# A change to a kernel

A Trainium2 kernel in raw Bass. Each change is traced through the code before it is run; then its result is given, and at the end why.

## The inputs

From the reference program:

~~~python
kernel_name = 'mk_gnn_preln_d1_gnn_r8_ca77dd'
_drawn_inputs = setup_inputs
def setup_inputs(seed: int=0):
    np.random.seed(seed)
    _w = jnp.asarray
    def _rec_inputs():
        import jax
        import jax.numpy as jnp
        _gk = jax.random.key(seed)
        x = -0.000202 + 1 * jax.random.normal(jax.random.fold_in(_gk, 1), (6250, 128), jnp.float32)
        src = jax.random.randint(jax.random.fold_in(_gk, 2), (200000,), 0, 6250, jnp.int32)
        dst = jnp.minimum((6250 * jax.random.uniform(jax.random.fold_in(_gk, 3), (200000,)) ** 2.0).astype(jnp.int32), 49999)
        _o = jnp.argsort(dst, stable=True)
        src = src[_o]
        dst = dst[_o]
        edge_attr_20 = jax.random.uniform(jax.random.fold_in(_gk, 11), (200000, 20), jnp.float32, 0.0, 1)
        edge_weight1 = jax.random.uniform(jax.random.fold_in(_gk, 13), (200000, 1), jnp.float32, 0.0, 1)
        return (x, src, dst, edge_attr_20, edge_weight1)
    x, src, dst, edge_attr_20, edge_weight1 = _rec_inputs()
    def _L0_gnn_setup():
        import jax, jax.numpy as jnp
        import numpy as np
        N_ATOMS = 6250
        N_PAIRS = 200000
        F = 128
        NF = 128
        RBF = 20
        LOG2 = float(np.log(2.0))
        def shifted_softplus(x):
            return jax.nn.softplus(x) - LOG2
        key = jax.random.key(seed)
        ks = jax.random.split(key, 12)
        inv = lambda n: 1.0 / np.sqrt(n)
        return {'atomic_embedding': jax.random.normal(ks[0], (N_ATOMS, F), jnp.float32), 'pair_indices': jax.random.randint(ks[1], (2, N_PAIRS), 0, N_ATOMS, jnp.int32), 'f_ij': jax.random.uniform(ks[2], (N_PAIRS, RBF), jnp.float32), 'f_ij_cutoff': jax.random.uniform(ks[3], (N_PAIRS, 1), jnp.float32), 'W_in': jax.random.normal(ks[4], (F, NF), jnp.float32) * inv(F), 'W_f1': jax.random.normal(ks[5], (RBF, NF), jnp.float32) * inv(RBF), 'b_f1': jnp.zeros((NF,), jnp.float32), 'W_f2': jax.random.normal(ks[6], (NF, NF), jnp.float32) * inv(NF), 'b_f2': jnp.zeros((NF,), jnp.float32), 'W_o1': jax.random.normal(ks[7], (NF, F), jnp.float32) * inv(NF), 'b_o1': jnp.zeros((F,), jnp.float32), 'W_o2': jax.random.normal(ks[8], (F, F), jnp.float32) * inv(F), 'b_o2': jnp.zeros((F,), jnp.float32)}
    _L0_gnn_all = _L0_gnn_setup()
    _L0_gnn_in = {k: v for k, v in _L0_gnn_all.items() if k in ('W_in', 'W_f1', 'b_f1', 'W_f2', 'b_f2', 'W_o1', 'b_o1', 'W_o2', 'b_o2')}
    del _L0_gnn_all
    return {'x': x, 'src': src, 'dst': dst, 'edge_attr_20': edge_attr_20, 'edge_weight1': edge_weight1, 'L0_gnn_W_in': _L0_gnn_in['W_in'], 'L0_gnn_W_f1': _L0_gnn_in['W_f1'], 'L0_gnn_b_f1': _L0_gnn_in['b_f1'], 'L0_gnn_W_f2': _L0_gnn_in['W_f2'], 'L0_gnn_b_f2': _L0_gnn_in['b_f2'], 'L0_gnn_W_o1': _L0_gnn_in['W_o1'], 'L0_gnn_b_o1': _L0_gnn_in['b_o1'], 'L0_gnn_W_o2': _L0_gnn_in['W_o2'], 'L0_gnn_b_o2': _L0_gnn_in['b_o2']}
def setup_inputs(seed=0):
    import zlib
    import numpy as np
    out = dict(_drawn_inputs(seed))
    spreads = {'L0_gnn_b_f1': (0.0, 0.1),
     'L0_gnn_b_f2': (0.0, 0.1),
     'L0_gnn_b_o1': (0.0, 0.1),
     'L0_gnn_b_o2': (0.0, 0.1)}
    factors = {}
    for name, (base, spread) in spreads.items():
        noise = np.random.default_rng([zlib.crc32(name.encode()), seed]).standard_normal(out[name].shape)
        drawn = base * np.exp(spread * noise) if base else spread * noise
        out[name] = jnp.asarray(drawn.astype(out[name].dtype))
    for name, factor in factors.items():
        out[name] = (out[name] * factor).astype(out[name].dtype)
    return out
~~~

## The kernel

This version passes the check below. Parts that the changes do not touch are left out, as marked.

~~~python
from contextlib import ExitStack
import math
import concourse.bass as bass
from concourse import mybir
P = 128
T = 4
CE = P * T
LAST_PEELED = 6
UNROLL = 4
def gnn_kernel(nc, x, src, dst, edge_attr, cutoff, W_in, W_f1, b_f1, W_f2, b_f2, W_o1, b_o1, W_o2, b_o2, out):
    fp32, bf16, i32, i16 = mybir.dt.float32, mybir.dt.bfloat16, mybir.dt.int32, mybir.dt.int16
    ALU, ACT, AX = mybir.AluOpType, mybir.ActivationFunctionType, mybir.AxisListType
    N, F = x.shape
    E, RBF = edge_attr.shape
    NCH = -(-E // CE)
    TAIL = E - CE
    REPEATED = (NCH - 1) * CE - TAIL
    assert N % P == 0 or -(-N // P) % 4 == 1
    assert REPEATED % T == 0 and REPEATED // T in (0, 32, 48, 64, 96) and F == P
    G = -(-NCH // P)
    rows_of = [min(P, NCH - g * P) for g in range(G)]
    NB = -(-N // P)
    NLAST = N - (NB - 1) * P
    NQ = -(-NB // 4)
    ACC_ROWS = -(-(N + P) // (10 * P)) * 10 * P
    LN2 = math.log(2.0)
    acc = [nc.dram_tensor(f"acc{t}", (ACC_ROWS, F), fp32, kind="Internal").ap() for t in range(T)]
    xw_parts = nc.dram_tensor("xw_parts", (N, 3 * F), bf16, kind="Internal").ap()
    src_rows = nc.dram_tensor("src_rows", (NCH, CE), i16, kind="Internal").ap()
    dst_rows = nc.dram_tensor("dst_rows", (NCH, CE), i16, kind="Internal").ap()
    ctx = ExitStack()
    with ctx:
        def sb(name, shape, dt=fp32):
            return ctx.enter_context(nc.sbuf_tensor(name, shape, dt))
        def pb(name, shape, dt=fp32):
            return ctx.enter_context(nc.psum_tensor(name, shape, dt))
        def sem(name):
            return ctx.enter_context(nc.semaphore(name))
        ident = sb("ident", [P, P])
        ones = sb("ones", [P, P])
# ... lines 41 to 45 left out
        spare_row = sb("spare_row", [P, 1])
        w_in = sb("w_in", [P, F])
        KA = T * RBF
        w_f1 = sb("w_f1", [KA + 1, T, F])
        w_f2 = sb("w_f2", [P, F])
        w_o1 = sb("w_o1", [P, F])
        w_o2 = sb("w_o2", [P, F])
# ... lines 53 to 60 left out
        ZB = 10
        assert ACC_ROWS // P % ZB == 0
        zeros = sb("zeros", [P, ZB * F])
# ... lines 64 to 68 left out
        EB = 4
        NPC = -(-NB // EB)
# ... lines 71 to 77 left out
        parts = shared_d[:, :].rearrange("p (h b k f) -> p h b k f", h=4, b=4, k=3)
        gathered = shared_d[:, :].rearrange("p (s t c) -> p s t c", s=4, t=T)
        chunk_i = shared_c[:, 0:2 * G * CE].bitcast(i32).rearrange("p (k g e) -> p k g e", k=2, g=G)
        chunk_f = shared_b[:, 0:3 * G * CE].rearrange("p (k g e) -> p k g e", k=3, g=G)
        shared_e = sb("shared_e", [P, max(G * CE, 2 * EB * F)])
        chunk_16 = shared_e[:, 0:G * CE].bitcast(i16).rearrange("p (k g e) -> p k g e", k=2, g=G)
# ... lines 84 to 86 left out
        diag = sb("diag", [P, G, 2, P])
        src_col = sb("src_col", [P, G * P, T])
        src_less_spare = sb("src_less_spare", [P, G * P, T])
        cut_col = sb("cut_col", [P, G * P, T])
        dst_col = sb("dst_col", [P, G * P, T], i32)
# ... lines 92 to 114 left out
        out_sb = shared_e[:, 0:2 * EB * F].rearrange("p (h b f) -> p h b f", h=2, b=EB)
        ps = [pb(f"ps{i}", [P, 512]) for i in range(8)]
        attrT_ps, hidden_ps = ps[0], ps[1]
        filter_ps, xg_ps, summed_ps = ps[2:4], ps[4:6], ps[6:8]
        s_xs = [sem(f"x_loaded{k}") for k in range(4)]
        s_w = sem("weights_loaded")
        s_chunks = [sem("src_loaded"), sem("dst_loaded"), sem("cutoff_loaded")]
        s_iota = sem("iota_done")
        s_const = sem("constants_ready")
        s_w1z = sem("w_f1_cleared")
        s_zero = sem("zeros_ready")
        s_accz = sem("accumulators_cleared")
        s_var = sem("variance_ready")
        s_std = sem("std_ready")
        s_chain = sem("dve_chain")
        s_norm = sem("normed_ready")
        s_tr = sem("hT_in_psum")
        s_hT = sem("hT_ready")
        s_xw = sem("xw_in_psum")
        s_hi = sem("xw_hi_ready")
        s_rest = sem("xw_rest_ready")
        s_mid = sem("xw_mid_ready")
        s_lo = sem("xw_lo_ready")
        s_parts = [sem(f"xw_parts_stored{k}") for k in range(4)]
        s_bias = sem("bias_sums_in_psum")
        s_biasr = sem("bias_rows_ready")
        s_ch16 = sem("chunk_rows_16_ready")
        s_rows = sem("chunk_rows_stored")
        s_chf = sem("chunk_rows_float_ready")
        s_colps = sem("columns_in_psum")
        s_col = sem("columns_ready")
        s_cut = sem("repeated_edges_cut")
        s_diag = sem("diagonals_ready")
        s_bps = sem("bases_in_psum")
# ... lines 149 to 193 left out
        s_res = sem("residual_ready")
        def quad(q):
            b = range(4 * q, min(4 * q + 4, NB))
            return b, (NLAST if b[-1] == NB - 1 and NLAST < P else P)
        def piece(q):
            return range(EB * q, min(EB * q + EB, NB))
        def stores_until(q_end, h):
            return len(range(h, q_end, 2))
        x_pieces = [range(k * NB // 4, (k + 1) * NB // 4) for k in range(4)]
        parts_stored = [len(range(h, NQ, 4)) for h in range(4)]
        ndma = sum(1 for g in range(G) if min(rows_of[g], NCH - 1 - g * P) > 0) + 1
        def steps(eng, step):
            turns = max(0, (NCH - 2 - LAST_PEELED) // UNROLL)
            for i in range(-2, LAST_PEELED):
                step(i, i % 4)
            if turns:
                with eng.Fori(0, turns) as turn:
                    for j in range(UNROLL):
                        step(turn * UNROLL + (LAST_PEELED + j), (LAST_PEELED + j) % 4)
            for i in range(LAST_PEELED + turns * UNROLL, NCH + 1):
                step(i, i % 4)
        def known(c):
            return type(c) is int
        def exists(c):
            return not known(c) or 0 <= c < NCH
        def after(eng, semaphore, c, per=1):
            if not known(c) or c >= 0:
                eng.wait_ge(semaphore, c * per + per)
        def after_slot(eng, semaphores, c, slot, dmas=1):
            if not known(c) or c >= 0:
                eng.wait_ge(semaphores[slot], (c - slot) * (4 * dmas) + 16 * dmas)
        def both_orders(eng, value_of, body):
            eng.wait_ge(s_flag, 1)
            flag = value_of()
            with eng.If(flag == 1):
                body(True)
            with eng.Else():
                body(False)
        block = ctx.enter_context(nc.Block())
        @block.sync
        def _(sp):
            for k, b in enumerate(x_pieces):
                whole = b if b[-1] < NB - 1 or NLAST == P else b[:-1]
                sp.dma_start(xs[:, whole[0]:whole[-1] + 1, :],
                             x[whole[0] * P:(whole[-1] + 1) * P, :].rearrange("(b p) f -> p b f", p=P)).then_inc(s_xs[k], 16)
                if len(whole) < len(b):
                    sp.dma_start(xs[0:NLAST, NB - 1, :], x[(NB - 1) * P:N, :]).then_inc(s_xs[k], 16)
            for k, a in ((1, dst), (0, src), (2, cutoff.rearrange("e o -> (e o)"))):
                tile = chunk_f if k == 2 else chunk_i
                for g in range(G):
                    r = min(rows_of[g], NCH - 1 - g * P)
                    if r > 0:
                        sp.dma_start(tile[0:r, k, g, :], a[g * P * CE:(g * P + r) * CE].rearrange("(c e) -> c e", e=CE)).then_inc(s_chunks[k], 16)
                r = (NCH - 1) % P
                sp.dma_start(tile[r:r + 1, k, G - 1, :], a[TAIL:E].rearrange("(c e) -> c e", e=CE)).then_inc(s_chunks[k], 16)
            for k, a in ((1, dst_rows), (0, src_rows)):
                sp.wait_ge(s_ch16, 2 - k)
                for g in range(G):
                    sp.dma_start(a[g * P:g * P + rows_of[g], :], chunk_16[0:rows_of[g], k, g, :]).then_inc(s_rows, 16)
            sp.wait_ge(s_rows, 16 * 2 * G)
            def loads(in_order):
                def step(i, m):
                    c, slot = i + 2, (m + 2) % 4
                    if not exists(c):
                        return
                    after(sp, s_aTp, c - 4)
                    if known(c) and c == NCH - 1:
                        rows = edge_attr[TAIL:E, :]
                    else:
                        rows = edge_attr[bass.ds(c * CE, CE), :]
                    sp.dma_start(attr[:, slot, :], rows.rearrange("(p t) k -> p (t k)", t=T)).then_inc(s_attr[slot], 16)
                    after(sp, s_first, c - 4)
                    sp.sem_inc(s_sp_go, 1)
                    sp.dma_start(src_b[:, slot, :], src_rows[bass.ds(c, 1), :].to_broadcast([P, CE])).then_inc(s_srcb[slot], 16)
                    if in_order:
                        after(sp, s_oh, c - 4)
                        sp.dma_start(dst_b[:, slot, :], dst_rows[bass.ds(c, 1), :].to_broadcast([P, CE])).then_inc(s_dstb[slot], 16)
                        base = sp.value_load(base_row[0:1, bass.ds(c, 1)], min_val=0, max_val=N - P)
                        after(sp, s_xgp, c - 4)
                        if known(c) and c == 0:
                            for h in range(4):
                                sp.wait_ge(s_parts[h], 16 * parts_stored[h])
                        sp.dma_start(xwin[:, slot, :], xw_parts[bass.ds(base, P), :]).then_inc(s_xwin[slot], 16)
                steps(sp, step)
            sp.wait_ge(s_base, 1)
            both_orders(sp, lambda: sp.value_load(in_order[0:1, 0:1], min_val=0, max_val=1), loads)
            for t in range(T):
                sp.wait_ge(s_scat[t], 16 * NCH)
            for q in range(NPC):
                b = piece(q)
                if q >= 4:
                    sp.wait_ge(s_add, q - 3)
                for t in range(T):
                    sp.dma_start(acc_sb[:, q % 4, t, 0:len(b) * F].rearrange("p (b f) -> p b f", f=F),
                                 acc[t][b[0] * P:(b[-1] + 1) * P, :].rearrange("(b p) f -> p b f", p=P)).then_inc(s_ald[q % 4], 16)
        @block.gpsimd
        def _(pool):
            nc.gpsimd.iota(column_no[:, :], [[1, P]], base=0, channel_multiplier=0,
                           allow_small_or_imprecise_dtypes=True).then_inc(s_iota, 1)
            nc.gpsimd.iota(row_no[:, :], [[0, 1]], base=0, channel_multiplier=1,
                           allow_small_or_imprecise_dtypes=True).then_inc(s_iota, 1)
            nc.gpsimd.memset(w_f1[:, :, :], 0.0).then_inc(s_w1z, 1)
            nc.gpsimd.memset(zeros[:, :], 0.0).then_inc(s_zero, 1)
            for k in (1, 0):
                pool.wait_ge(s_chunks[k], 16 * ndma)
                for g in range(G):
                    last = nc.gpsimd.tensor_copy(chunk_f[0:rows_of[g], k, g, :], chunk_i[0:rows_of[g], k, g, :])
                last.then_inc(s_chf, 1)
                for g in range(G):
                    last = nc.gpsimd.tensor_copy(chunk_16[0:rows_of[g], k, g, :].rearrange("c (t p) -> c p t", t=T),
                                                 chunk_i[0:rows_of[g], k, g, :].rearrange("c (p t) -> c p t", t=T))
                last.then_inc(s_ch16, 1)
            clears = [(t, k) for t in range(T) for k in range(ACC_ROWS // P // ZB)]
            pool.wait_ge(s_zero, 1)
            def clear():
                t, k = clears.pop(0)
                pool.dma_start(acc[t].rearrange("(k p r) f -> k p (r f)", p=P, r=ZB)[k], zeros[:, :]).then_inc(s_accz, 16)
            n_clears = len(clears)
            while len(clears) > NQ:
                clear()
            for q in range(NQ):
                blocks, last = quad(q)
                pool.wait_ge(s_lo, q + 1)
                if last == P:
                    pool.dma_start(xw_parts[4 * q * P:(4 * q + len(blocks)) * P, :].rearrange("(b p) c -> p b c", p=P),
                                   parts[:, q % 4, 0:len(blocks), :, :].rearrange("p b k f -> p b (k f)")).then_inc(s_parts[q % 4], 16)
                else:
                    pool.dma_start(xw_parts[blocks[-1] * P:N, :],
                                   parts[0:last, q % 4, 0, :, :].rearrange("p k f -> p (k f)")).then_inc(s_parts[q % 4], 16)
                if clears:
                    clear()
            while clears:
                clear()
            pool.wait_ge(s_accz, 16 * n_clears)
            for h in range(4):
                pool.wait_ge(s_parts[h], 16 * parts_stored[h])
            def scatters(in_order):
                def step(i, m):
                    c, slot = i + 1, (m + 1) % 4
                    if not in_order and exists(c):
                        after(pool, s_xgp, c - 4)
                        after(pool, s_dnow, c)
                        pool.sem_inc(s_go, 1)
                        for t in range(T):
                            nc.gpsimd.indirect_dma_start(
                                out=gathered[:, slot, t, :], out_offset=None, in_=xw_parts[:, :],
                                in_offset=bass.IndirectOffsetOnAxis(ap=dst_now[:, slot, t:t + 1], axis=0)).then_inc(s_gath[slot], 16)
                    c, slot = i - 1, (m - 1) % 4
                    if exists(c):
                        after(pool, s_idx, c)
                        after(pool, s_s, c)
                        for t in range(T):
                            after(pool, s_scat[t], c - 1, 16)
                            pool.sem_inc(s_go, 1)
                            nc.gpsimd.indirect_dma_start(
                                out=acc[t], out_offset=bass.IndirectOffsetOnAxis(ap=target[:, slot, t:t + 1], axis=0),
                                in_=summed[:, slot, t * F:(t + 1) * F], in_offset=None,
                                compute_op=ALU.add).then_inc(s_scat[t], 16)
                steps(pool, step)
            both_orders(pool, lambda: pool.value_load(in_order[0:1, 0:1], min_val=0, max_val=1), scatters)
            for q in range(NPC + 4):
                if q < NPC:
                    n, h = len(piece(q)) * F, q % 4
                    pool.wait_ge(s_ald[h], 16 * T * (q // 4 + 1))
                    nc.gpsimd.tensor_tensor(acc_sb[:, h, 2, 0:n], acc_sb[:, h, 2, 0:n], acc_sb[:, h, 3, 0:n], ALU.add).then_inc(s_add23, 1)
                if q >= 4:
                    b, h = piece(q - 4), q % 2
                    pool.wait_ge(s_o, q - 3)
                    if b[-1] == NB - 1 and NLAST < P:
                        pool.dma_start(out[b[-1] * P:N, :], out_sb[0:NLAST, h, 0, :]).then_inc(s_ost[h], 16)
                    else:
                        pool.dma_start(out[b[0] * P:(b[-1] + 1) * P, :].rearrange("(b p) f -> p b f", p=P),
                                       out_sb[:, h, 0:len(b), :]).then_inc(s_ost[h], 16)
            for h in range(2):
                pool.wait_ge(s_ost[h], 16 * stores_until(NPC, h))
        @block.scalar
        def _(act):
            for tile, a in ((w_in, W_in), (w_f2, W_f2), (w_o1, W_o1), (w_o2, W_o2)):
                act.dma_start(tile[:, :], a).then_inc(s_w, 16)
            act.dma_start(bo1[:, :], b_o1.rearrange("(p o) -> p o", o=1)).then_inc(s_w, 16)
            for tile, a in ((bf2_row, b_f2), (bo2_row, b_o2)):
                act.dma_start(tile[:, :], a.rearrange("(o f) -> o f", o=1).to_broadcast([P, F])).then_inc(s_w, 16)
            act.wait_ge(s_w1z, 1)
            for t in range(T):
                act.dma_start(w_f1[t * RBF:(t + 1) * RBF, t, :], W_f1).then_inc(s_w, 16)
                act.dma_start(w_f1[KA:KA + 1, t, :], b_f1.rearrange("(o f) -> o f", o=1)).then_inc(s_w, 16)
            for n, k in enumerate((1, 0, 2)):
                col = (src_col, dst_col, cut_col)[k]
                for g in range(G):
                    j, r = n * G + g, rows_of[g]
                    act.wait_ge(s_colps, j + 1)
                    nc.scalar.activation(col[:, g * P:g * P + r, :],
                                         ps[4 + j % 2][:, 0:T * r].rearrange("p (t c) -> p c t", t=T), ACT.Copy).then_inc(s_col, 1)
            act.wait_ge(s_var, 1)
            nc.scalar.activation(std[:, :], std[:, :], ACT.Sqrt).then_inc(s_std, 1)
            nc.scalar.preload_act_table_set("natural_log_exp_and_others")
            def relu(q):
                blocks, last = quad(q)
                w = (len(blocks) - 1) * P + last
                act.wait_ge(s_tr, q + 1)
                if q >= 2:
                    act.wait_ge(s_xw, q - 1)
                nc.scalar.activation(hT[:, q % 2, 0:w], ps[q % 2][:, 0:w], ACT.Relu).then_inc(s_hT, 1)
            def high(q):
                blocks, last = quad(q)
                n = len(blocks)
                r = P if n > 1 else last
                act.wait_ge(s_xw, q + 1)
                if q >= 4:
                    act.wait_ge(s_parts[q % 4], 16 * (q // 4))
                nc.scalar.activation(parts[0:r, q % 4, 0:n, 0, :], ps[2 + q % 2][0:r, 0:n * F].rearrange("p (b f) -> p b f", f=F),
                                     ACT.Copy).then_inc(s_hi, 1)
            def middle(q):
                blocks, last = quad(q)
                n = len(blocks)
                r = P if n > 1 else last
                act.wait_ge(s_rest, q + 1)
                nc.scalar.activation(parts[0:r, q % 4, 0:n, 1, :], rest[0:r, q % 2, 0:n * F].rearrange("p (b f) -> p b f", f=F),
                                     ACT.Copy).then_inc(s_mid, 1)
            for q in range(NQ + 1):
                if q < NQ:
                    relu(q)
                if q >= 1:
                    high(q - 1)
                    middle(q - 1)
            def evacuate(in_order):
                def step(i, m):
                    c = i + 2
                    if exists(c):
                        after(act, s_aTp, c)
                        after(act, s_hp, c - 2)
                        nc.scalar.activation(attrT[0:KA, m % 2, :], attrT_ps[0:KA, m % 2 * P:m % 2 * P + P],
                                             ACT.Copy).then_inc(s_aT, 1)
                    c, odd = i + 1, (m + 1) % 2
                    if exists(c):
                        after(act, s_hp, c)
                        after(act, s_h, c - 2)
                        nc.scalar.activation(hidden_exp[:, odd, :], hidden_ps[:, :], ACT.Abs).then_inc(s_size, 1)
                        after(act, s_size, c)
                        nc.scalar.activation(hidden_exp[:, odd, :], hidden_exp[:, odd, :], ACT.Exp, scale=-1.0).then_inc(s_exp, 1)
                        after(act, s_exp, c)
                        nc.scalar.activation(hidden_exp[:, odd, :], hidden_exp[:, odd, :], ACT.Ln, bias=1.0).then_inc(s_log, 1)
                    c, odd = i, m % 2
                    if exists(c):
                        after(act, s_xgp, c)
                        after(act, s_msg, c - 2)
                        for t in range(T):
                            last = nc.scalar.activation(xg[:, odd, t * F:(t + 1) * F], xg_ps[odd][:, t * F:(t + 1) * F], ACT.Copy,
                                                        scale=cut_col[:, bass.ds(c, 1), t])
                        last.then_inc(s_xg, 1)
                    c, odd, slot = i - 1, (m - 1) % 2, (m - 1) % 4
                    if exists(c):
                        after(act, s_sp, c)
                        for t in range(T):
                            after(act, s_scat[t], c - 4, 16)
                        nc.scalar.activation(summed[:, slot, :], summed_ps[odd][:, :], ACT.Copy).then_inc(s_s, 1)
                steps(act, step)
            act.wait_ge(s_ones, 1)
# ... lines 452 to 454 left out
            for q in range(NPC + 1):
                if q < NPC:
                    n, h = len(piece(q)) * P, q % 2
                    act.wait_ge(s_tp, q + 1)
                    if q >= 2:
                        act.wait_ge(s_o1, q - 1)
                    nc.scalar.activation(totalT[:, h, 0:n], ps[2 + h][:, 0:n], ACT.Copy).then_inc(s_t, 1)
                if q >= 1:
                    k, h = q - 1, (q - 1) % 2
# ... lines 464 to 475 left out
        def _(dve):
            chain = [0]
            def link(ins):
                chain[0] += 1
                ins.then_inc(s_chain, 1)
                dve.wait_ge(s_chain, chain[0])
            V = nc.vector
# ... lines 483 to 488 left out
            for k in range(3):
                V.tensor_scalar(is_row[:, k:k + 1], row_no[:, 0:1], float(k), None, ALU.is_equal)
            V.tensor_scalar(spare_row[:, :], row_no[:, 0:1], float(N), None, ALU.add).then_inc(s_const, 1)
            dve.wait_ge(s_const, 1)
            link(V.memset(meanvar[:, :, :], 0.0))
            for k, blocks in enumerate(x_pieces):
                dve.wait_ge(s_xs[k], 32 if k == 3 and NLAST < P else 16)
                for b in blocks:
                    r = P if b < NB - 1 else NLAST
# ... lines 498 to 502 left out
            link(last)
            V.tensor_scalar(std[:, :], meanvar[:, :, 1], 1e-5, None, ALU.add).then_inc(s_var, 1)
            dve.wait_ge(s_chf, 1)
            for g in range(G):
# ... lines 507 to 517 left out
            for g in range(G):
                r = rows_of[g]
                V.tensor_scalar(diag[0:r, g, 0, 0:r], ident[0:r, 0:r], dst_min[0:r, g:g + 1], None, ALU.mult)
                last = V.tensor_scalar(diag[0:r, g, 1, 0:r], ident[0:r, 0:r], spread[0:r, g:g + 1], None, ALU.mult)
            last.then_inc(s_diag, 1)
            dve.wait_ge(s_std, 1)
            link(V.reciprocal(rstd[:, :], std[:, :]))
            def normalize(q):
                for b in quad(q)[0]:
                    r = P if b < NB - 1 else NLAST
                    last = V.tensor_scalar(normed[0:r, b, :], xs[0:r, b, :], meanvar[0:r, b, 0:1], rstd[0:r, b:b + 1],
                                           ALU.subtract, ALU.mult)
                last.then_inc(s_norm, 1)
            def rest_of(q):
                blocks, last = quad(q)
                n = len(blocks)
                r = P if n > 1 else last
                dve.wait_ge(s_hi, q + 1)
                if q >= 2:
                    dve.wait_ge(s_lo, q - 1)
                V.tensor_tensor(rest[0:r, q % 2, 0:n * F].rearrange("p (b f) -> p b f", f=F),
                                ps[2 + q % 2][0:r, 0:n * F].rearrange("p (b f) -> p b f", f=F),
                                parts[0:r, q % 4, 0:n, 0, :], ALU.subtract).then_inc(s_rest, 1)
            def low(q):
                blocks, last = quad(q)
                n = len(blocks)
                r = P if n > 1 else last
                dve.wait_ge(s_mid, q + 1)
                V.tensor_tensor(parts[0:r, q % 4, 0:n, 2, :],
                                rest[0:r, q % 2, 0:n * F].rearrange("p (b f) -> p b f", f=F),
                                parts[0:r, q % 4, 0:n, 1, :], ALU.subtract).then_inc(s_lo, 1)
            normalize(0)
            normalize(1)
            for q in range(NQ + 1):
                if q + 2 < NQ:
                    normalize(q + 2)
                if q == 1:
                    dve.wait_ge(s_bps, 1)
                    V.tensor_scalar(window_col[:, 0:NCH], ps[6][:, 0:NCH], row_no[:, 0:1], None, ALU.add)
                    V.tensor_copy(base_row[0:1, 0:NCH], ps[6][0:1, 0:NCH]).then_inc(s_base, 1)
                    link(V.tensor_reduce(far[0:1, 0:1], ps[7][0:1, 0:NCH], AX.X, ALU.max))
                    V.tensor_scalar(in_order[0:1, 0:1], far[0:1, 0:1], float(P), None, ALU.is_lt).then_inc(s_flag, 1)
                if q < NQ:
                    rest_of(q)
                if q >= 1:
                    low(q - 1)
            dve.wait_ge(s_col, 3 * G)
            if REPEATED:
                V.memset(cut_col[0:REPEATED // T, NCH - 1, :], 0.0).then_inc(s_cut, 1)
            V.tensor_scalar(src_less_spare[:, 0:NCH, :], src_col[:, 0:NCH, :], spare_row[:, 0:1], None, ALU.subtract)
            dve.wait_ge(s_w, 16 * (7 + 2 * T))
            dve.wait_ge(s_bias, 1)
            V.scalar_tensor_tensor(bo2_row[:, :], ps[4][:, F:2 * F], -LN2, bo2_row[:, :], ALU.mult, ALU.add)
            link(V.scalar_tensor_tensor(bf2_row[:, :], ps[4][:, 0:F], -LN2, bf2_row[:, :], ALU.mult, ALU.add))
            link(V.tensor_copy(bf2_hi[:, :], bf2_row[:, :]))
            link(V.tensor_tensor(bf2_rest[:, :], bf2_row[:, :], bf2_hi[:, :], ALU.subtract))
            link(V.tensor_copy(bf2_mid[:, :], bf2_rest[:, :]))
            V.tensor_scalar(bf2_sum[:, :], bf2_hi[:, :], is_row[:, 0:1], None, ALU.mult)
            link(V.tensor_tensor(bf2_rest[:, :], bf2_rest[:, :], bf2_mid[:, :], ALU.subtract))
            link(V.scalar_tensor_tensor(bf2_sum[:, :], bf2_mid[:, :], is_row[:, 1:2], bf2_sum[:, :], ALU.mult, ALU.add))
            for t in range(T):
                last = V.scalar_tensor_tensor(bf2_parts[:, t, :], bf2_rest[:, :], is_row[:, 2:3], bf2_sum[:, :], ALU.mult, ALU.add)
            last.then_inc(s_biasr, 1)
            dve.wait_ge(s_biasr, 1)
            def work(in_order):
                def step(i, m):
                    c, slot, odd = i + 1, (m + 1) % 4, (m + 1) % 2
                    if in_order and exists(c):
                        after_slot(dve, s_dstb, c, slot)
                        after(dve, s_xgp, c - 2)
                        V.tensor_scalar(onehot[:, odd, :], dst_b[:, slot, :], window_col[:, bass.ds(c, 1)], None,
                                        ALU.is_equal).then_inc(s_oh, 1)
                    if not in_order and exists(c):
                        after_slot(dve, s_gath, c - 4, slot, T)
                        V.tensor_copy(dst_now[:, slot, :], dst_col[:, bass.ds(c, 1), :].rearrange("p o t -> p (o t)")).then_inc(s_dnow, 1)
                    if exists(i + 1):
                        after(dve, s_log, i + 1)
                        after(dve, s_fp, i - 1)
                        V.scalar_tensor_tensor(hidden[:, (m + 1) % 2, :], hidden_ps[:, :], 0.0, hidden_exp[:, (m + 1) % 2, :],
                                               ALU.max, ALU.add).then_inc(s_h, 1)
                    c, slot, odd = i, m, m % 2
                    if exists(c):
                        after_slot(dve, s_srcb, c, slot)
                        after(dve, s_sp, c - 2)
                        V.tensor_tensor(same[:, odd, :].rearrange("p (t e) -> p t e", t=T),
                                        src_b[:, slot, :].rearrange("p (t e) -> p t e", t=T),
                                        src_col[:, bass.ds(c, 1), :].rearrange("p o t -> p (o t)").unsqueeze(2).to_broadcast([P, T, P]),
                                        ALU.is_equal).then_inc(s_same, 1)
                        for t in range(T):
                            last = V.scalar_tensor_tensor(same_earlier[:, odd, t * P:(t + 1) * P], src_b[:, slot, t * P:(t + 1) * P],
                                                          src_col[:, bass.ds(c, 1), t], earlier[:, :],
                                                          ALU.is_equal, ALU.mult, accum_out=n_earlier[:, slot, t:t + 1])
                        last.then_inc(s_first, 1)
                        if not in_order:
                            after_slot(dve, s_gath, c, slot, T)
                            after(dve, s_xg, c - 2)
                            g = gathered[:, slot, :, :]
                            V.tensor_tensor(two_parts, g[:, :, 0:F], g[:, :, F:2 * F], ALU.add).then_inc(s_two, 1)
                            after(dve, s_two, c)
                            V.tensor_tensor(xg_ps[odd][:, :].rearrange("p (t f) -> p t f", t=T), two_parts,
                                            g[:, :, 2 * F:3 * F], ALU.add).then_inc(s_xgp, 1)
                        after(dve, s_fp, c)
                        after(dve, s_xg, c)
                        V.tensor_tensor(message[:, odd, :], filter_ps[odd][:, :], xg[:, odd, :], ALU.mult).then_inc(s_msg, 1)
                        after(dve, s_first, c)
                        V.scalar_tensor_tensor(picked[:, slot, :], n_earlier[:, slot, :], 0.0,
                                               src_less_spare[:, bass.ds(c, 1), :].rearrange("p o t -> p (o t)"),
                                               ALU.is_equal, ALU.mult).then_inc(s_pick, 1)
                        after(dve, s_pick, c)
                        for t in range(T):
                            after(dve, s_scat[t], c - 4, 16)
                        V.tensor_scalar(target[:, slot, :], picked[:, slot, :], spare_row[:, 0:1], None,
                                        ALU.add).then_inc(s_idx, 1)
                steps(dve, step)
# ... lines 632 to 636 left out
            def add_up(q):
                n, h = len(piece(q)) * F, q % 4
                dve.wait_ge(s_ald[h], 16 * T * (q // 4 + 1))
                V.tensor_tensor(acc_sb[:, h, 0, 0:n], acc_sb[:, h, 0, 0:n], acc_sb[:, h, 1, 0:n], ALU.add).then_inc(s_add01, 1)
                dve.wait_ge(s_add01, q + 1)
                dve.wait_ge(s_add23, q + 1)
                if q >= 2:
                    dve.wait_ge(s_tp, q - 1)
                V.tensor_tensor(total[:, q % 2, 0:n], acc_sb[:, h, 0, 0:n], acc_sb[:, h, 2, 0:n], ALU.add).then_inc(s_add, 1)
            def out_hidden(q):
                n, h = len(piece(q)) * P, q % 2
                dve.wait_ge(s_lo1, q + 1)
                if q >= 2:
                    dve.wait_ge(s_o2, q - 1)
                V.tensor_tensor(hid_o[:, h, 0:n], relu_o[:, h, 0:n], size_o[:, h, 0:n], ALU.add).then_inc(s_o1s, 1)
            def finish(q):
                b, h = piece(q), q % 2
                r = NLAST if b[-1] == NB - 1 else P
                dve.wait_ge(s_o2, q + 1)
                if q >= 2:
                    dve.wait_ge(s_ost[h], 16 * stores_until(q - 1, h))
                V.tensor_tensor(out_sb[0:r, h, 0:len(b), :], ps[6 + h][0:r, 0:len(b) * F].rearrange("p (b f) -> p b f", f=F),
                                xs[0:r, b[0]:b[-1] + 1, :], ALU.add).then_inc(s_o, 1)
# ... lines 660 to 667 left out
        def _(pe):
            MM, TR = nc.tensor.matmul, nc.tensor.transpose
            pe.wait_ge(s_const, 1)
            def tr(q):
                blocks, last = quad(q)
                pe.wait_ge(s_norm, q + 1)
                if q >= 2:
                    pe.wait_ge(s_hT, q - 1)
                for j, b in enumerate(blocks):
                    r = last if j == len(blocks) - 1 else P
                    ins = TR(ps[q % 2][:, j * P:j * P + r], normed[0:r, b, :], ident[0:r, 0:r])
                ins.then_inc(s_tr, 1)
            def product(q):
                blocks, last = quad(q)
                pe.wait_ge(s_hT, q + 1)
                if q >= 2:
                    pe.wait_ge(s_rest, q - 1)
                for j, b in enumerate(blocks):
                    r = last if j == len(blocks) - 1 else P
                    ins = MM(ps[2 + q % 2][0:r, j * F:(j + 1) * F], hT[:, q % 2, j * P:j * P + r], w_in[:, :], start=True, stop=True)
                ins.then_inc(s_xw, 1)
            for n, k in enumerate((1, 0, 2)):
                if k < 2:
                    pe.wait_ge(s_chf, 2 - k)
                else:
                    pe.wait_ge(s_chunks[2], 16 * ndma)
                for g in range(G):
                    j, r = n * G + g, rows_of[g]
                    if j >= 2:
                        pe.wait_ge(s_col, j - 1)
                    for t in range(T):
                        ins = TR(ps[4 + j % 2][:, t * r:(t + 1) * r],
                                 chunk_f[0:r, k, g, :].rearrange("c (p t) -> c t p", t=T)[:, t, :], ident[0:r, 0:r])
                    ins.then_inc(s_colps, 1)
            pe.wait_ge(s_diag, 1)
            for k in range(2):
                for g in range(G):
                    r = rows_of[g]
                    ins = MM(ps[6 + k][:, g * P:g * P + r], ones[0:r, :], diag[0:r, g, k, 0:r], start=True, stop=True)
            ins.then_inc(s_bps, 1)
            pe.wait_ge(s_w, 16 * (7 + 2 * T))
            pe.wait_ge(s_col, 3 * G)
            MM(ps[4][:, 0:F], ones[:, :], w_f2[:, :], start=True, stop=True)
            MM(ps[4][:, F:2 * F], ones[:, :], w_o2[:, :], start=True, stop=True).then_inc(s_bias, 1)
            for q in range(NQ + 1):
                if q < NQ:
                    tr(q)
                if q >= 1:
                    product(q - 1)
            pe.wait_ge(s_biasr, 1)
            def products(in_order):
                def step(i, m):
                    c, slot, odd = i + 2, (m + 2) % 4, m % 2
                    if exists(c):
                        after_slot(pe, s_attr, c, slot)
                        after(pe, s_aT, c - 1)
                        TR(attrT_ps[0:KA, odd * P:odd * P + P], attr[:, slot, :], ident[:, :]).then_inc(s_aTp, 1)
                    c, odd = i + 1, (m + 1) % 2
                    if exists(c):
                        after(pe, s_aT, c)
                        after(pe, s_h, c - 1)
                        for t in range(T):
                            ins = MM(hidden_ps[:, t * P:(t + 1) * P], w_f1[:, t, :], attrT[0:KA + 1, odd, :], start=True, stop=True)
                        ins.then_inc(s_hp, 1)
                    c, slot, odd = i, m, m % 2
                    if in_order and exists(c):
                        after(pe, s_oh, c)
                        after_slot(pe, s_xwin, c, slot)
                        after(pe, s_xg, c - 2)
                        for t in range(T):
                            for k in range(3):
                                ins = MM(xg_ps[odd][:, t * F:(t + 1) * F], onehot[:, odd, t * P:(t + 1) * P],
                                         xwin[:, slot, k * F:(k + 1) * F], start=(k == 0), stop=(k == 2))
                        ins.then_inc(s_xgp, 1)
                    if exists(c):
                        after(pe, s_h, c)
                        after(pe, s_msg, c - 2)
                        MM(filter_ps[odd][:, :], ones_bf[:, :], bf2_parts[:, :, :].rearrange("p t f -> p (t f)"),
                           start=True, stop=False, skip_group_check=True)
                        for t in range(T):
                            ins = MM(filter_ps[odd][:, t * F:(t + 1) * F], hidden[:, odd, t * P:(t + 1) * P], w_f2[:, :],
                                     start=False, stop=(t == T - 1), skip_group_check=True)
                        ins.then_inc(s_fp, 1)
                    c, odd = i - 1, (m - 1) % 2
                    if exists(c):
                        after(pe, s_same, c)
                        after(pe, s_msg, c)
                        after(pe, s_s, c - 2)
                        for t in range(T):
                            ins = MM(summed_ps[odd][:, t * F:(t + 1) * F], same[:, odd, t * P:(t + 1) * P],
                                     message[:, odd, t * F:(t + 1) * F], start=True, stop=True)
                        ins.then_inc(s_sp, 1)
                steps(pe, step)
            both_orders(pe, lambda: pe.value_load(in_order[0:1, 0:1], min_val=0, max_val=1), products)
            for q in range(NPC + 2):
                if q < NPC:
# ... lines 764 to 767 left out
                    for j in range(n):
                        ins = TR(ps[2 + h][:, j * P:(j + 1) * P], total[:, h, j * F:(j + 1) * F], ident[:, :])
                    ins.then_inc(s_tp, 1)
                if 1 <= q < NPC + 1:
                    k, h = q - 1, (q - 1) % 2
                    n = len(piece(k)) * P
                    pe.wait_ge(s_t, k + 1)
                    if k >= 2:
                        pe.wait_ge(s_lo1, k - 1)
                    MM(ps[4 + h][:, 0:n], w_o1[:, :], totalT[:, h, 0:n], start=True, stop=True).then_inc(s_o1, 1)
                if q >= 2:
                    k, h = q - 2, q % 2
# ... lines 780 to 782 left out
                    for j in range(len(piece(k))):
                        ins = MM(ps[6 + h][:, j * F:(j + 1) * F], hid_o[:, h, j * P:(j + 1) * P], w_o2[:, :], start=True, stop=True)
                    ins.then_inc(s_o2, 1)
_INS = ['x', 'src', 'dst', 'edge_attr_20', 'edge_weight1', 'L0_gnn_W_in', 'L0_gnn_W_f1', 'L0_gnn_b_f1', 'L0_gnn_W_f2',
        'L0_gnn_b_f2', 'L0_gnn_W_o1', 'L0_gnn_b_o1', 'L0_gnn_W_o2', 'L0_gnn_b_o2']
def kernel(**inputs):
# ... lines 789 to 794 left out
    for name in _INS:
        a = _np.ascontiguousarray(inputs[name])
        arrays[f"in_{name}_dram"] = a
        args.append(nc.dram_tensor(f"in_{name}_dram", a.shape, _mybir.dt.from_np(a.dtype), kind="ExternalInput").ap())
    shape = arrays["in_x_dram"].shape
    args.append(nc.dram_tensor("out_dram", shape, _mybir.dt.float32, kind="ExternalOutput").ap())
# ... lines 801 to 804 left out
~~~

## The check

Each version is built for the chip and then run in the instruction-level simulator with its race detector on. The run must end, and the outputs must be finite and agree with the reference within bounds. A version can fail by a data race, a semaphore race, a deadlock, NaN or inf, wrong values, a read of memory that it has not written, or a refusal by the build. The simulator fills memory that was never written with NaN and refuses most reads of bytes that still belong to an earlier tile.

## Change 1, to the kernel above

~~~diff
--- before.py
+++ after.py
@@ -124,6 +124,8 @@
         s_w1z = sem("w_f1_cleared")
         s_zero = sem("zeros_ready")
         s_accz = sem("accumulators_cleared")
+        s_accz_late = sem("accumulators_cleared_late")
+        s_less = sem("src_less_spare_ready")
         s_var = sem("variance_ready")
         s_std = sem("std_ready")
         s_chain = sem("dve_chain")
@@ -202,6 +204,17 @@
         x_pieces = [range(k * NB // 4, (k + 1) * NB // 4) for k in range(4)]
         parts_stored = [len(range(h, NQ, 4)) for h in range(4)]
         ndma = sum(1 for g in range(G) if min(rows_of[g], NCH - 1 - g * P) > 0) + 1
+        clears = [(t, k) for t in range(T) for k in range(ACC_ROWS // P // ZB)]
+        early = min(8, len(clears))
+        late = min(early + NQ // 2, len(clears))
+        rows_at = (4, 9)
+        def acc_piece(t, k):
+            return acc[t].rearrange("(k p r) f -> k p (r f)", p=P, r=ZB)[k]
+        def store_rows(sp, n):
+            sp.wait_ge(s_ch16, n + 1)
+            k, a = ((1, dst_rows), (0, src_rows))[n]
+            for g in range(G):
+                sp.dma_start(a[g * P:g * P + rows_of[g], :], chunk_16[0:rows_of[g], k, g, :]).then_inc(s_rows, 16)
         def steps(eng, step):
             turns = max(0, (NCH - 2 - LAST_PEELED) // UNROLL)
             for i in range(-2, LAST_PEELED):
@@ -246,10 +259,25 @@
                         sp.dma_start(tile[0:r, k, g, :], a[g * P * CE:(g * P + r) * CE].rearrange("(c e) -> c e", e=CE)).then_inc(s_chunks[k], 16)
                 r = (NCH - 1) % P
                 sp.dma_start(tile[r:r + 1, k, G - 1, :], a[TAIL:E].rearrange("(c e) -> c e", e=CE)).then_inc(s_chunks[k], 16)
-            for k, a in ((1, dst_rows), (0, src_rows)):
-                sp.wait_ge(s_ch16, 2 - k)
-                for g in range(G):
-                    sp.dma_start(a[g * P:g * P + rows_of[g], :], chunk_16[0:rows_of[g], k, g, :]).then_inc(s_rows, 16)
+            sp.wait_ge(s_zero, 1)
+            for t, k in clears[0:early]:
+                sp.dma_start(acc_piece(t, k), zeros[:, :]).then_inc(s_accz, 16)
+            for q in range(NQ):
+                if q in rows_at:
+                    store_rows(sp, rows_at.index(q))
+                blocks, last = quad(q)
+                sp.wait_ge(s_lo, q + 1)
+                if last == P:
+                    sp.dma_start(xw_parts[4 * q * P:(4 * q + len(blocks)) * P, :].rearrange("(b p) c -> p b c", p=P),
+                                 parts[:, q % 4, 0:len(blocks), :, :].rearrange("p b k f -> p b (k f)")).then_inc(s_parts[q % 4], 16)
+                else:
+                    sp.dma_start(xw_parts[blocks[-1] * P:N, :],
+                                 parts[0:last, q % 4, 0, :, :].rearrange("p k f -> p (k f)")).then_inc(s_parts[q % 4], 16)
+                if q % 2 == 1 and early + q // 2 < late:
+                    sp.dma_start(acc_piece(*clears[early + q // 2]), zeros[:, :]).then_inc(s_accz, 16)
+            for n in range(2):
+                if rows_at[n] >= NQ:
+                    store_rows(sp, n)
             sp.wait_ge(s_rows, 16 * 2 * G)
             def loads(in_order):
                 def step(i, m):
@@ -303,30 +331,17 @@
                     last = nc.gpsimd.tensor_copy(chunk_16[0:rows_of[g], k, g, :].rearrange("c (t p) -> c p t", t=T),
                                                  chunk_i[0:rows_of[g], k, g, :].rearrange("c (p t) -> c p t", t=T))
                 last.then_inc(s_ch16, 1)
-            clears = [(t, k) for t in range(T) for k in range(ACC_ROWS // P // ZB)]
-            pool.wait_ge(s_zero, 1)
-            def clear():
-                t, k = clears.pop(0)
-                pool.dma_start(acc[t].rearrange("(k p r) f -> k p (r f)", p=P, r=ZB)[k], zeros[:, :]).then_inc(s_accz, 16)
-            n_clears = len(clears)
-            while len(clears) > NQ:
-                clear()
-            for q in range(NQ):
-                blocks, last = quad(q)
-                pool.wait_ge(s_lo, q + 1)
-                if last == P:
-                    pool.dma_start(xw_parts[4 * q * P:(4 * q + len(blocks)) * P, :].rearrange("(b p) c -> p b c", p=P),
-                                   parts[:, q % 4, 0:len(blocks), :, :].rearrange("p b k f -> p b (k f)")).then_inc(s_parts[q % 4], 16)
-                else:
-                    pool.dma_start(xw_parts[blocks[-1] * P:N, :],
-                                   parts[0:last, q % 4, 0, :, :].rearrange("p k f -> p (k f)")).then_inc(s_parts[q % 4], 16)
-                if clears:
-                    clear()
-            while clears:
-                clear()
-            pool.wait_ge(s_accz, 16 * n_clears)
+            pool.wait_ge(s_col, 3 * G)
+            pool.wait_ge(s_const, 1)
+            nc.gpsimd.tensor_scalar(src_less_spare[:, 0:NCH, :], src_col[:, 0:NCH, :], spare_row[:, 0:1], None,
+                                    ALU.subtract).then_inc(s_less, 1)
             for h in range(4):
                 pool.wait_ge(s_parts[h], 16 * parts_stored[h])
+            for t, k in clears[late:]:
+                pool.dma_start(acc_piece(t, k), zeros[:, :]).then_inc(s_accz_late, 16)
+            pool.wait_ge(s_accz, 16 * late)
+            if late < len(clears):
+                pool.wait_ge(s_accz_late, 16 * (len(clears) - late))
             def scatters(in_order):
                 def step(i, m):
                     c, slot = i + 1, (m + 1) % 4
@@ -377,13 +392,6 @@
             for t in range(T):
                 act.dma_start(w_f1[t * RBF:(t + 1) * RBF, t, :], W_f1).then_inc(s_w, 16)
                 act.dma_start(w_f1[KA:KA + 1, t, :], b_f1.rearrange("(o f) -> o f", o=1)).then_inc(s_w, 16)
-            for n, k in enumerate((1, 0, 2)):
-                col = (src_col, dst_col, cut_col)[k]
-                for g in range(G):
-                    j, r = n * G + g, rows_of[g]
-                    act.wait_ge(s_colps, j + 1)
-                    nc.scalar.activation(col[:, g * P:g * P + r, :],
-                                         ps[4 + j % 2][:, 0:T * r].rearrange("p (t c) -> p c t", t=T), ACT.Copy).then_inc(s_col, 1)
             act.wait_ge(s_var, 1)
             nc.scalar.activation(std[:, :], std[:, :], ACT.Sqrt).then_inc(s_std, 1)
             nc.scalar.preload_act_table_set("natural_log_exp_and_others")
@@ -410,12 +418,22 @@
                 act.wait_ge(s_rest, q + 1)
                 nc.scalar.activation(parts[0:r, q % 4, 0:n, 1, :], rest[0:r, q % 2, 0:n * F].rearrange("p (b f) -> p b f", f=F),
                                      ACT.Copy).then_inc(s_mid, 1)
+            def column(j):
+                n, g = divmod(j, G)
+                r = rows_of[g]
+                act.wait_ge(s_colps, j + 1)
+                nc.scalar.activation((dst_col, cut_col, src_col)[n][:, g * P:g * P + r, :],
+                                     ps[4 + j % 2][:, 0:T * r].rearrange("p (t c) -> p c t", t=T), ACT.Copy).then_inc(s_col, 1)
             for q in range(NQ + 1):
                 if q < NQ:
                     relu(q)
                 if q >= 1:
                     high(q - 1)
                     middle(q - 1)
+                if 2 <= q < 3 * G + 2:
+                    column(q - 2)
+            for j in range(max(0, NQ - 1), 3 * G):
+                column(j)
             def evacuate(in_order):
                 def step(i, m):
                     c = i + 2
@@ -551,7 +569,7 @@
             for q in range(NQ + 1):
                 if q + 2 < NQ:
                     normalize(q + 2)
-                if q == 1:
+                if q == 3 or (q == NQ and NQ < 3):
                     dve.wait_ge(s_bps, 1)
                     V.tensor_scalar(window_col[:, 0:NCH], ps[6][:, 0:NCH], row_no[:, 0:1], None, ALU.add)
                     V.tensor_copy(base_row[0:1, 0:NCH], ps[6][0:1, 0:NCH]).then_inc(s_base, 1)
@@ -564,7 +582,6 @@
             dve.wait_ge(s_col, 3 * G)
             if REPEATED:
                 V.memset(cut_col[0:REPEATED // T, NCH - 1, :], 0.0).then_inc(s_cut, 1)
-            V.tensor_scalar(src_less_spare[:, 0:NCH, :], src_col[:, 0:NCH, :], spare_row[:, 0:1], None, ALU.subtract)
             dve.wait_ge(s_w, 16 * (7 + 2 * T))
             dve.wait_ge(s_bias, 1)
             V.scalar_tensor_tensor(bo2_row[:, :], ps[4][:, F:2 * F], -LN2, bo2_row[:, :], ALU.mult, ALU.add)
@@ -579,6 +596,7 @@
                 last = V.scalar_tensor_tensor(bf2_parts[:, t, :], bf2_rest[:, :], is_row[:, 2:3], bf2_sum[:, :], ALU.mult, ALU.add)
             last.then_inc(s_biasr, 1)
             dve.wait_ge(s_biasr, 1)
+            dve.wait_ge(s_less, 1)
             def work(in_order):
                 def step(i, m):
                     c, slot, odd = i + 1, (m + 1) % 4, (m + 1) % 2
@@ -686,34 +704,41 @@
                     r = last if j == len(blocks) - 1 else P
                     ins = MM(ps[2 + q % 2][0:r, j * F:(j + 1) * F], hT[:, q % 2, j * P:j * P + r], w_in[:, :], start=True, stop=True)
                 ins.then_inc(s_xw, 1)
-            for n, k in enumerate((1, 0, 2)):
-                if k < 2:
+            def column(j):
+                n, g = divmod(j, G)
+                k, r = (1, 2, 0)[n], rows_of[g]
+                if k == 2:
+                    pe.wait_ge(s_chunks[2], 16 * ndma)
+                else:
                     pe.wait_ge(s_chf, 2 - k)
-                else:
-                    pe.wait_ge(s_chunks[2], 16 * ndma)
-                for g in range(G):
-                    j, r = n * G + g, rows_of[g]
-                    if j >= 2:
-                        pe.wait_ge(s_col, j - 1)
-                    for t in range(T):
-                        ins = TR(ps[4 + j % 2][:, t * r:(t + 1) * r],
-                                 chunk_f[0:r, k, g, :].rearrange("c (p t) -> c t p", t=T)[:, t, :], ident[0:r, 0:r])
-                    ins.then_inc(s_colps, 1)
-            pe.wait_ge(s_diag, 1)
-            for k in range(2):
-                for g in range(G):
-                    r = rows_of[g]
-                    ins = MM(ps[6 + k][:, g * P:g * P + r], ones[0:r, :], diag[0:r, g, k, 0:r], start=True, stop=True)
-            ins.then_inc(s_bps, 1)
-            pe.wait_ge(s_w, 16 * (7 + 2 * T))
-            pe.wait_ge(s_col, 3 * G)
-            MM(ps[4][:, 0:F], ones[:, :], w_f2[:, :], start=True, stop=True)
-            MM(ps[4][:, F:2 * F], ones[:, :], w_o2[:, :], start=True, stop=True).then_inc(s_bias, 1)
+                if j >= 2:
+                    pe.wait_ge(s_col, j - 1)
+                for t in range(T):
+                    ins = TR(ps[4 + j % 2][:, t * r:(t + 1) * r],
+                             chunk_f[0:r, k, g, :].rearrange("c (p t) -> c t p", t=T)[:, t, :], ident[0:r, 0:r])
+                ins.then_inc(s_colps, 1)
+            def bases():
+                pe.wait_ge(s_diag, 1)
+                for k in range(2):
+                    for g in range(G):
+                        r = rows_of[g]
+                        ins = MM(ps[6 + k][:, g * P:g * P + r], ones[0:r, :], diag[0:r, g, k, 0:r], start=True, stop=True)
+                ins.then_inc(s_bps, 1)
             for q in range(NQ + 1):
                 if q < NQ:
                     tr(q)
                 if q >= 1:
                     product(q - 1)
+                    if q == 1:
+                        bases()
+                    if q - 1 < 3 * G:
+                        column(q - 1)
+            for j in range(NQ, 3 * G):
+                column(j)
+            pe.wait_ge(s_w, 16 * (7 + 2 * T))
+            pe.wait_ge(s_col, 3 * G)
+            MM(ps[4][:, 0:F], ones[:, :], w_f2[:, :], start=True, stop=True)
+            MM(ps[4][:, F:2 * F], ones[:, :], w_o2[:, :], start=True, stop=True).then_inc(s_bias, 1)
             pe.wait_ge(s_biasr, 1)
             def products(in_order):
                 def step(i, m):
~~~

### Trace

1. The hunks in order, with E=200000, CE=512, NCH=391, G=4 (rows 128,128,128,7), NB=49, NLAST=106, NQ=13 and ACC_ROWS=6400.
   - Two new semaphores: `s_accz_late` and `s_less`.
   - `clears` (4*5=20 pieces), `early`=8, `late`=14, `rows_at`=(4, 9), `acc_piece` and `store_rows` become shared helpers.
   - Sync takes over the first 14 clears, the `xw_parts` stores and the row stores.
   - GpSimd loses that block, gains a `tensor_scalar` into `src_less_spare`, and keeps 6 late clears.
   - Scalar's column copies move from before the Sqrt into the q loop. Their order becomes dst, cut, src.
   - Vector moves its use of ps[6] and ps[7] from q=1 to q=3, drops its own `src_less_spare`, and waits on `s_less`.
   - Tensor moves the columns (ps[4], ps[5]) and bases (ps[6], ps[7]) into the q loop. Its waits on `s_w` and `s_col` and the bias products move to after that loop.

2. Clears. Do the counts meet? Sync issues pieces 0 to 7, then at q=1,3,5,7,9,11 the indices 8+q//2 = 8 to 13. That is 14 increments of 16, and the pool waits for 16*14=224. Pieces 14 to 19 raise `s_accz_late` to 96, and the wait is 16*6=96. All 20 pieces are covered once.

3. `zeros` on the pool's own late DMAs. `pool.wait_ge(s_zero, 1)` is gone, and the memset is on the same engine. Is it ordered? Sync executes `sp.wait_ge(s_zero, 1)` before any parts store, and the pool waits for every `s_parts[h]` before the late clears. The chain memset, Sync, store, pool closes it.

4. Parts stores. `sp.wait_ge(s_lo, q + 1)` precedes store q. Scalar's `high(q)` for q>=4 waits `s_parts[q % 4]` at 16*(q//4), so `high(4)` needs store 0 and `high(12)` needs three stores on slot 0. `parts_stored` is 4,3,3,3, which matches 13 stores. At q=4 and q=9 Sync also waits `s_ch16` at 1 and 2. The pool raises these before it reaches its `s_col` wait, so there is no cycle there.

5. `src_less_spare` on the pool. Its inputs are SBUF fp32, so PSUM is not involved. `src_col[:, 0:391, :]` is filled by the src copies (384+7 columns), and `pool.wait_ge(s_col, 12)` covers all twelve. `spare_row` is the write that raises `s_const`, and the pool waits for it. Vector's reads in `work` come after `dve.wait_ge(s_less, 1)`. The old Vector write is gone, so no second writer exists.

6. Column order. Tensor uses (1, 2, 0) and Scalar uses (dst_col, cut_col, src_col), so they agree. k=1 waits `s_chf`>=1, k=0 waits `s_chf`>=2, and k=2 waits `s_chunks[2]`>=80 (`ndma`=5). Indices: Tensor runs column(0) at q=1 up to column(11) at q=12. Scalar runs column(0) at q=2 up to column(11) at q=13. Both trailing loops are empty. Bank reuse: column(2) on ps[4] waits `s_col`>=1, and column(11) waits >=10, so each bank is emptied first.

7. Deadlock test of the interleaving. Tensor at q=3 runs column(2) and needs Scalar's column(0), which follows `relu(2)`, `high(1)` and `middle(1)`. Those need `s_tr` 3 and `s_xw` 2 from Tensor's q=2, and `s_rest` 2 from Vector's q=1. In general, Tensor at q needs Scalar's trip q-1, which needs only Tensor's trip q-1. `bases()` at Tensor's q=1 waits `s_diag`, which Vector raises before `normalize(0)`. Vector at q=3 waits `s_bps`, which is available by then. No cycle appears.

8. Overlays. `chunk_f` lies in `shared_b`, and the columns now read it later. Can Sync's edge loads overwrite it? Sync passes `s_lo`>=13 first, which implies `product(12)`, and that follows column(11) on Tensor. Sync's loads are therefore safe whatever shares the buffer. Whether `normed` or another setup tile shares it is in left-out lines, so no claim is made.

9. The waits removed with the Tensor block. Before the change the q loop was preceded by `pe.wait_ge(s_diag, 1)`, `pe.wait_ge(s_w, 16 * (7 + 2 * T))` and `pe.wait_ge(s_col, 3 * G)`. `s_diag` moved into `bases()`, and `s_col` is needed only by ps[4] for the bias products. What did `s_w` protect? `product(q)` reads it directly: `MM(ps[2 + q % 2]..., hT[...], w_in[:, :], ...)`. `w_in` is written by `act.dma_start(tile[:, :], a).then_inc(s_w, 16)`, the first of the fifteen weight DMAs.

10. Is there another path to `product(0)`? Its own waits are `s_hT`>=1 and, for q>=2, `s_rest`>=q-1. Before it on Tensor stand `s_const`, `s_norm` 1 and 2, and nothing else: `bases()` and column(0) follow `product(0)`. `s_hT` comes from Scalar's `relu(0)`. Scalar issued the `w_in` DMA earlier but waits only on `s_w1z`, `s_var` and `s_tr`. Issuing is not completion: the Trainium skill's DMA page says the ordering available to an author is the completion semaphore at its full increment.

11. Does anyone else consume `s_w` early and pass it on? The printed waits are Vector's `dve.wait_ge(s_w, 240)`, after its whole q loop, and Tensor's, now after its q loop. Both come after `product(12)`. Sync and the pool never wait on it in the printed lines. The x loads use `s_xs` and the chunk loads use `s_chunks`; neither says anything about Scalar's weight DMA. Left-out Vector lines 483 to 488, 498 to 502 and 507 to 517 sit among the constants, variance and dst statistics, and no printed line suggests a weight wait there.

12. Would the bytes be there in time? Probably: the DMA is issued at the start, while `product(0)` follows the variance, Sqrt, normalization and transpose chain. Wrong values or NaN are therefore unlikely, but the write of `w_in` and thirteen sets of Tensor reads remain unordered on every schedule. A detector working from ordering reports this however far apart they fall. `w_f2` and `w_o2` keep their wait, since the bias products still follow `s_w`.

13. Weighing. The clears, stores, columns and `src_less_spare` all close. The unguarded read of `w_in` in `product(0)` is certain from the printed lines and comes early in the run. The forecast is a data race on the SBUF tile `w_in` between Scalar's load and Tensor's first product.

Verdict before the run: it fails with a data race (chance of passing: 5 in 100).

### Result

The version failed with a data race.

~~~text
RaceCondition: Single-core race (core 0)
READ(w_in) without proper synchronization with prior op WRITE(w_in) that updates weights_loaded to 16, but this READ only waited on weights_loaded >= 0. The prior op is SDMA packets on HWDGE queue of Activation (qActDynamicHW) engines 0,1,2,3,4,5,6,7,8,9,10,11,12,13,14,15 (#0 on engine 0).
Prior Instruction I-1775 : ACT DMACopy out=[dt.float32@w_in_set:[[128, 128], [1, 128]]] in=[dt.float32@in_L0_gnn_W_in_dram_set:[[128, 128], [1, 128]]] queue=qActDynamicHW mode=Copy oob_is_err=True cce_op=AluOpType.bypass single_packet=False ant_dge_precooked=True  update:S[weights_loaded]+=16
Current Instruction I-4525 :  PE Matmult wait:S[hT_ready]>=1 out=[dt.float32@ps2_set:[[512, 128], [1, 128]]] in=[dt.float32@w_in_set:[[128, 128], [1, 128]], dt.float32@hT_set:[[1024, 128], [1, 128]]] start_tensor_calc=True stop_tensor_calc=True tile_size=(128, 128) tile_position=(0, 0) 
~~~

## Trying a fix

Steps 9 to 12 found this fault. I-1775 is the `w_in` DMA on `qActDynamicHW`, which raises `weights_loaded` to 16; I-4525 is the Tensor read in `product(0)`, with `hT_ready` at 1 and `weights_loaded` only at 0.

~~~diff
--- before.py
+++ after.py
@@ -728,4 +728,6 @@
                 if q < NQ:
                     tr(q)
+                if q == 1:
+                    pe.wait_ge(s_w, 16 * (7 + 2 * T))
                 if q >= 1:
                     product(q - 1)
~~~

The wait for all fifteen DMAs, 240, stands before `product(0)` and covers every later product. A smaller count would not single out the `w_in` load on the shared semaphore. Scalar issues all fifteen after `s_w1z` alone, before any Tensor product is needed, so no cycle arises. The remaining risk is a hidden race: `hT` or `rest`, placed in left-out lines, may share bytes with `chunk_f`, which the columns now read later. Chance of passing: 84 in 100.

The patched version passed the check.

The run confirms a cure in the simulator; it was not run on a chip. `product(0)` now waits for fourteen loads it does not read, an overlap given up; `pe.wait_ge(s_w, 16 * (7 + 2 * T))` below the loop is redundant. "`weights_loaded` only at 0" is the count waited on, not the value. "after `s_w1z` alone" fits eight loads; seven precede that wait. The `hT` and `rest` risk guessed at left-out lines.

## Why change 1 failed

Data has landed only once a DMA's full completion increment has arrived, which is the rule of the Trainium skill's DMA page. Before the change, Tensor's wait for 240 stood in front of its q loop. It was written beside the bias products, yet it also protected every `product(q)`. A chip is exposed too, since a late load would feed old bytes to the product.

The trace in hindsight. The forecast was right, by the true cause. Steps 9 and 10 decided it: step 9 listed the waits that left with the moved Tensor block, and step 10 checked the waits still ahead of `product(0)`. Step 1 is false in one detail: Sync does not take over the row stores, since the earlier kernel's Sync block already issued them to `dst_rows` and `src_rows`; they only move into its q loop. Step 7's "needs only Tensor's trip q-1" is too narrow: Scalar's trip also needs Vector's `rest_of` through `s_rest` and, from `high(4)` on, Sync's stores through `s_parts`. Neither slip touches the verdict. The recounts hold: 15 weight DMAs give 240, 14 and 6 clears give 224 and 96, `ndma` is 5, and the column loops end at index 11.

Steps 8 and 11 touch left-out lines and say so. Step 12's "Probably" about timing is a guess, and no run shows it. The message settles step 11's doubt for the first product. The patched version's pass supports the closings of steps 2 to 7 in the simulator only, and none of those hunks was tested alone. No second fault showed.

To carry over. When a block moves past a loop together with its semaphore waits, list every DMA-loaded tile that the loop reads, and find for each a wait on the full completion count that still precedes the first read, on the reading engine itself or on another engine whose later signal the reader waits for. A wait written beside one consumer may have been covering another.
